# A change to a kernel

A Trainium2 kernel in Tile for eight cores. Each change is traced through the code before it is run; then its result is given, and at the end why.

## The inputs

From the reference program:

~~~python
kernel_name = 'mk_macaron_d1_jaxref_r8_4dd77e'
~~~

The reference program's inputs, by name, type and shape, before any split over the cores:

~~~text
L0_attn_x: bfloat16 [8, 512, 128]
L0_attn_w_q: bfloat16 [128, 128]
L0_attn_w_k: bfloat16 [128, 128]
L0_attn_w_v: bfloat16 [128, 128]
L0_attn_w_o: bfloat16 [128, 128]
L0_attn_rel_emb: bfloat16 [65, 8]
L0_ffn_Wg: bfloat16 [8, 128, 512]
L0_ffn_Wu: bfloat16 [8, 128, 512]
L0_ffn_Wd: bfloat16 [8, 512, 128]
~~~

## The kernel

This version passes the check below.

~~~python
from contextlib import nullcontext
import numpy as np
import ml_dtypes
import concourse.bass as bass
from concourse import mybir
ACT = mybir.ActivationFunctionType
ALU = mybir.AluOpType
BF = mybir.dt.bfloat16
F32 = mybir.dt.float32
I32 = mybir.dt.int32
L, C, H, D, E, F = 512, 128, 16, 8, 8, 512
NB = L // 128
HL = L // 2
def input_shard_spec():
    return {"L0_attn_x": (("core_a", "core_b", "hbm"), None, None)}
def _bf(a):
    return np.ascontiguousarray(a).astype(ml_dtypes.bfloat16)
def _consts():
    p = np.arange(128)
    d, j4, c4, h16 = p % 8, (p // 8) % 4, p // 32, p // 8
    inv = 1.0 / 10000.0 ** (np.arange(0, D, 2) / D)
    iv = inv[d // 2]
    angk = np.arange(L)[None, :] * iv[(p // 4) % 8][:, None]
    trigk = np.stack([np.cos(angk), np.sin(angk)], 1)
    qc = np.arange(128)
    pos = 16 * (qc // 4)[None, :] + 4 * c4[:, None] + (qc % 4)[None, :]
    angq = pos * iv[:, None]
    trigq = np.stack([np.cos(angq), np.sin(angq)], 1)
    trig = np.concatenate([trigq.reshape(128, 256), trigk.reshape(128, 1024)], 1)
    m4 = (j4[:, None] == np.arange(4)[None, :]) * 1.0
    sel = np.zeros((128, 4, 32))
    for c in range(4):
        for q in range(4):
            for dd in range(8):
                sel[32 * c + 8 * q + dd, c, dd] = 1.0
    p36 = np.zeros((128, 128))
    for i in range(4):
        for dd in range(8):
            p36[32 * i + dd, 8 * i + dd] = 1.0
        p36[32 * i + 8, 32 + i] = 1.0
    k, cc, bb, q4 = np.ogrid[0:128, 0:4, 0:8, 0:4]
    caus = (16 * bb + 4 * cc + q4 >= k) * 1.0
    a1 = np.zeros((128, 64))
    for j in range(32):
        a1[32 - j, j] += 1.0
        a1[0, j] -= 1.0
        a1[j + 1, 32 + j] += 1.0
        a1[0, 32 + j] -= 1.0
    same_d = d[:, None] == d[None, :]
    repq = np.stack([same_d & (c4[:, None] == c4[None, :]) & (j4[:, None] == j) for j in range(4)], 1) * 1.0
    cb = np.concatenate([sel.reshape(128, 128), p36, a1, repq.reshape(128, 512), caus.reshape(128, 128)], 1)
    return _bf(np.eye(128)), _bf(cb), m4.astype(np.float32), trig.astype(np.float32)
def kernel(tc, ins, outs):
    nc = tc.nc
    PE, DVE, SC, GP, SP = nc.tensor, nc.vector, nc.scalar, nc.gpsimd, nc.sync
    id_np, cb_np, cf_np, trig_np = _consts()
    id_d = nc.inline_tensor(id_np, name="cst_id")
    cb_d = nc.inline_tensor(cb_np, name="cst_bf")
    cf_d = nc.inline_tensor(cf_np, name="cst_f32")
    trig_d = nc.inline_tensor(trig_np, name="cst_trig")
    x_d = ins["L0_attn_x"]
    out_d = outs[0]
    WR = 272
    d_r = nc.dram_tensor("scr_r", [128 * WR], BF)
    d_t = nc.dram_tensor("scr_t", [128 * 1280], BF)
    d_j = nc.dram_tensor("scr_j", [256], BF)
    with tc.sbuf_pool(name="cst", bufs=1) as cst, tc.sbuf_pool(name="wrk", bufs=1) as wrk, tc.sbuf_pool(name="rot", bufs=3) as rot, tc.psum_pool(name="ps", bufs=1) as ps:
        x0 = cst.tile([128, NB, C], BF, name="x0")
        ident = cst.tile([128, 128], BF, name="ident")
        wg = cst.tile([128, E, F], BF, name="wg")
        wu = cst.tile([128, E, F], BF, name="wu")
        wd = cst.tile([128, E, 4, C], BF, name="wd")
        cb = cst.tile([128, cb_np.shape[1]], BF, name="cb")
        m4 = cst.tile([128, 4], F32, name="m4")
        trig = cst.tile([128, 1280], F32, name="trig")
        wqkvo = cst.tile([128, 4, C], BF, name="wqkvo")
        rel = cst.tile([33, D], BF, name="rel")
        rel0 = cst.tile([128, D], BF, name="rel0")
        zero = cst.tile([128, 1280], BF, name="zero")
        mhalf = cst.tile([128, 2], F32, name="mhalf")
        junk = cst.tile([128, 2], F32, name="junk")
        GP.memset(mhalf[:], -0.5)
        GP.memset(junk[:], 1.0)
        GP.tensor_tensor(junk[:, 0:1], junk[:, 0:1], mhalf[:, 0:1], ALU.pow)
        for hf in range(2):
            SP.dma_start(out=x0[:, 2 * hf:2 * hf + 2], in_=x_d[0, hf * HL:(hf + 1) * HL].rearrange("(p s) c -> p s c", s=2))
        SC.dma_start(out=ident[:], in_=id_d[:, :])
        def ld(eng, t, nm, e0, e1):
            if nm == "Wd":
                eng.dma_start(out=t[:, e0:e1], in_=ins["L0_ffn_Wd"][e0:e1].rearrange("e (p j) c -> p e j c", j=4))
            else:
                eng.dma_start(out=t[:, e0:e1], in_=ins["L0_ffn_" + nm][e0:e1].rearrange("e p f -> p e f"))
        ld(SP, wg, "Wg", 0, 1)
        ld(SC, wu, "Wu", 0, 1)
        ld(SC, wd, "Wd", 0, 1)
        ld(SP, wu, "Wu", 1, 2)
        for e0, e1 in ((1, 2), (2, 4), (4, 6), (6, 8)):
            ld(SP, wg, "Wg", e0, e1)
            if e0 > 1:
                ld(SP, wu, "Wu", e0, e1)
            ld(SP, wd, "Wd", e0, e1)
        SP.dma_start(out=rel[:], in_=ins["L0_attn_rel_emb"][0:33, :])
        for i, n in enumerate("qkvo"):
            SP.dma_start(out=wqkvo[:, i, :], in_=ins[f"L0_attn_w_{n}"][:, :])
        SP.dma_start(out=cb[:], in_=cb_d[:, :])
        SP.dma_start(out=m4[:], in_=cf_d[:, :])
        SP.dma_start(out=rel0[:], in_=ins["L0_attn_rel_emb"][0:1, :].to_broadcast([128, D]))
        SP.dma_start(out=trig[:], in_=trig_d[:, :])
        sel = cb[:, 0:128].rearrange("p (c r) -> p c r", c=4)
        p36, a1 = cb[:, 128:164], cb[:, 256:320]
        repq = cb[:, 320:832].rearrange("p (g m) -> p g m", g=4)
        caus = cb[:, 832:960].rearrange("p (c q) -> p c q", c=4)
        trigq = trig[:, 0:256].rearrange("p (t q) -> p t q", t=2)
        trigk = trig[:, 256:1280].rearrange("p (t l) -> p t l", t=2)
        wT = cst.tile([128, 6, C], BF, name="wT")
        rw = cst.tile([128, WR], BF, name="rw")
        tw = cst.tile([128, 1280], BF, name="tw")
        vs = cst.tile([128, NB, H, 32], BF, name="vs")
        warm = cst.tile([128, 8], F32, name="warm")
        DVE.memset(warm[:], 0.0)
        idle = cst.tile([128, 512], BF, name="idle")
        DVE.memset(idle[:], 0.0)
        SC.activation(warm[:], warm[:], ACT.Silu)
        def s_tile(nm):
            return ps.tile([128, 2, 512], F32, name=nm, tag="s", bufs=3)
        def y_tile(nm, tag, shape=(128, 512)):
            return ps.tile(list(shape), F32, name=nm, tag=tag, bufs=1)
        def ln_stats(xs, hf, nm):
            st = wrk.tile([128, 2, 6], F32, name=f"st{nm}")
            mv = wrk.tile([128, 2, 2], F32, name=f"mv{nm}")
            hv = wrk.tile([128, 2], F32, name=f"hv{nm}")
            rs = wrk.tile([128, 2], F32, name=f"rs{nm}")
            xh = wrk.tile([128, 2, C], BF, name=f"xh{nm}")
            for b in range(2):
                DVE.bn_stats(out=st[:, b], in_=xs[:, 2 * hf + b])
            for b in range(2):
                DVE.bn_aggr(out=mv[:, b], in_=st[:, b])
            DVE.tensor_scalar(hv[:], mv[:, :, 1], 1e-5, None, ALU.add)
            GP.tensor_tensor(rs[:], hv[:], mhalf[:], ALU.pow)
            for b in range(2):
                DVE.tensor_scalar(xh[:, b], xs[:, 2 * hf + b], mv[:, b, 0:1], rs[:, b:b + 1], ALU.subtract, ALU.mult)
            return xh
        def ln_transpose(xh, tp, xT, token_order):
            for b in range(2):
                PE.transpose(tp[:, b * 128:(b + 1) * 128], xh[:, b], ident[:])
            if token_order:
                DVE.tensor_copy(xT.rearrange("c (p s) -> c s p", s=2), tp[:, 0:HL].rearrange("c (s p) -> c s p", s=2))
            else:
                DVE.tensor_copy(xT, tp[:, 0:HL])
        def keep_clock(t, n):
            for _ in range(n):
                PE.matmul(t, lhsT=idle[:, 0:128], rhs=idle[:, 0:t.shape[-1]], start=True, stop=True, skip_group_check=True)
        chains = []
        def tick():
            for g in list(chains):
                if next(g, "end") == "end":
                    chains.remove(g)
        def drain():
            while chains:
                tick()
        def ffn_stream(xT, y, nm, depth=2):
            pend = []
            started = [False, False]
            left = [E * 4 * 2] * 2
            def down(depth):
                if len(pend) <= depth:
                    return
                h, e, js, hs = pend.pop(0)
                for jj, j in enumerate(js):
                    for hi, hf in enumerate(hs):
                        for b in range(2):
                            left[hf] -= 1
                            col = (jj * len(hs) + hi) * HL + b * 128
                            PE.matmul(y[hf][:, b * 128:(b + 1) * 128], lhsT=h[:, col:col + 128], rhs=wd[:, e, j], start=not started[hf], stop=left[hf] < 2, skip_group_check=True)
                            started[hf] = True
            def step(e, js, hs, alt=False):
                p = s_tile("p" + nm)
                for w, t in ((wg, 0), (wu, 1)):
                    for jj, j in enumerate(js):
                        n = len(hs) * HL
                        PE.matmul(p[:, t, jj * n:(jj + 1) * n], lhsT=w[:, e, j:512:4], rhs=xT[:, hs[0] * HL:hs[0] * HL + n], start=jj == 0, stop=True, skip_group_check=True)
                s = rot.tile([128, 512], BF, name="s" + nm, tag="fs")
                h = rot.tile([128, 512], BF, name="h" + nm, tag="fh", bufs=7)
                SC.activation(s[:], p[:, 0], ACT.Silu)
                if alt:
                    u = rot.tile([128, 512], BF, name="u" + nm, tag="fu")
                    SC.copy(out=u[:], in_=p[:, 1])
                    GP.tensor_tensor(h[:], u[:], s[:], ALU.mult)
                else:
                    DVE.tensor_tensor(h[:], p[:, 1], s[:], ALU.mult)
                pend.append((h, e, js, hs))
                down(depth)
            def flush():
                while pend:
                    down(0)
            return step, flush
        def prep_weights():
            wps = ps.tile([128, 4, C], BF, name="wps", tag="s", bufs=3)
            for i in range(4):
                PE.transpose(wps[:, i], wqkvo[:, i], ident[:])
            DVE.tensor_scalar(wT[:, 0], wps[:, 0], float(D) ** -0.5, None, ALU.mult)
            DVE.tensor_copy(wT[:, 2].rearrange("p (r g) -> p g r", g=4), wps[:, 1].rearrange("p (g r) -> p g r", g=4))
            DVE.tensor_copy(wT[:, 4:6], wps[:, 2:4])
            yield
            for k, g in ((0, 1), (2, 4)):
                src = wT[:, k].rearrange("p (a t g) -> p a t g", t=2, g=g)
                dst = wT[:, k + 1].rearrange("p (a t g) -> p a t g", t=2, g=g)
                GP.tensor_scalar(dst[:, :, 0], src[:, :, 1], -1.0, None, ALU.mult)
                GP.tensor_copy(dst[:, :, 1], src[:, :, 0])
            GP.memset(zero[:], 0.0)
            SP.dma_start(out=d_r[:].rearrange("(p f) -> p f", p=128), in_=zero[:, 0:WR])
            SP.dma_start(out=d_t[:].rearrange("(p f) -> p f", p=128), in_=zero[:])
            GP.memset(vs[:], 0.0)
            GP.memset(vs[:, :, :, D:D + 1], 1.0)
            yield
            relrep = wrk.tile([33, 16, D], BF, name="relrep")
            GP.tensor_copy(relrep[:], rel[:].unsqueeze(1).to_broadcast([33, 16, D]))
            pr = s_tile("pr")
            PE.matmul(pr[:, 0, 0:32], lhsT=relrep[:].rearrange("p a b -> p (a b)"), rhs=a1[0:33, 32:64], start=True, stop=True)
            PE.matmul(pr[0:32, 1, 0:D], lhsT=a1[0:33, 0:32], rhs=rel[:], start=True, stop=True)
            xr = wrk.tile([128, 32], BF, name="xr")
            DVE.tensor_copy(xr[:], pr[:, 0, 0:32])
            xj = wrk.tile([32, D], BF, name="xj")
            DVE.tensor_copy(xj[:], pr[0:32, 1, 0:D])
            SP.dma_start(out=d_j[:].rearrange("(j d) -> j d", d=D), in_=xj[:])
            SP.dma_start(out=bass.AP(d_r, 113, [[8 * WR + 1, 16], [WR, 8], [1, 32]]), in_=xr[:])
            SP.dma_start(out=bass.AP(d_t, 0, [[1288, 128], [1, 256]]), in_=bass.AP(d_j, 0, [[0, 128], [1, 256]]))
            SP.dma_start(out=rw[:], in_=d_r[:].rearrange("(p f) -> p f", p=128))
            SP.dma_start(out=tw[:], in_=d_t[:].rearrange("(p f) -> p f", p=128))
            yield
        qbd = [cst.tile([128, 4, 4, 64], BF, name=f"qbd{i}") for i in range(2)]
        qb4 = [cst.tile([128, 4, 4, 64], BF, name=f"qb4{i}") for i in range(2)]
        ktr = cst.tile([128, 4, L], BF, name="ktr")
        x1 = cst.tile([128, NB, C], F32, name="x1")
        x2 = cst.tile([128, NB, C], F32, name="x2")
        xTa = [cst.tile([128, HL], BF, name=f"xTa{i}") for i in range(2)]
        xTc = cst.tile([128, L], BF, name="xTc")
        def prep_attn(hf, tpb, pvb):
            t0 = hf * HL
            xh = ln_stats(x1, hf, f"n{hf}")
            for _ in range(1 if hf else 4):
                yield
            def idle(n):
                for _ in range(0 if hf else n):
                    yield
            ln_transpose(xh, tpb(), xTa[hf][:], True)
            yield
            xT = xTa[hf]
            xc = xT[:].rearrange("p (n c q) -> p c n q", c=4, q=4)
            pq = s_tile("pq")
            for t in range(2):
                for g in range(4):
                    for c in range(4):
                        PE.matmul(pq[32 * c:32 * c + 32, 0, (t * 4 + g) * 64:(t * 4 + g + 1) * 64], lhsT=wT[:, t, 32 * g:32 * g + 32], rhs=xc[:, c], start=t == 0 and g == 0, stop=True, skip_group_check=True)
            for t in range(2):
                PE.matmul(pq[:, 1, t * HL:(t + 1) * HL], lhsT=wT[:, 2 + t], rhs=xT[:], start=t == 0, stop=True, skip_group_check=True)
            kr = rot.tile([128, 2, HL], F32, name="kr", tag="kr", bufs=2)
            SC.copy(out=kr[:], in_=pq[:, 1].rearrange("p (t l) -> p t l", t=2))
            kT = rot.tile([128, HL], BF, name="kT", tag="kT", bufs=2)
            GP.tensor_tensor(kr[:], kr[:], trigk[:, :, t0:t0 + HL], ALU.mult)
            GP.tensor_tensor(kT[:], kr[:, 0], kr[:, 1], ALU.add)
            for c in range(4):
                SP.dma_start(out=ktr[32 * c:32 * c + 32, :, t0:t0 + HL], in_=kT[:])
            urgent = tc.high_priority if hf else nullcontext
            with urgent():
                tq = rot.tile([128, 2, 4, 64], F32, name="tq", tag="tk", bufs=2)
                for t in range(2):
                    DVE.tensor_tensor(tq[:, t], pq[:, 0, t * 256:(t + 1) * 256].rearrange("p (g q) -> p g q", g=4), trigq[:, t, hf * 64:hf * 64 + 64].unsqueeze(1).to_broadcast([128, 4, 64]), ALU.mult)
                qc = rot.tile([128, 4, 64], BF, name="qc", tag="qc", bufs=2)
                DVE.tensor_tensor(qc[:], tq[:, 0], tq[:, 1], ALU.add)
                for j in range(4):
                    DVE.tensor_scalar(qbd[hf][:, j], qc[:], m4[:, j:j + 1], None, ALU.mult)
            yield
            yield from idle(2)
            pb = s_tile("pb")
            for j in range(4):
                PE.matmul(pb[:, j // 2, (j % 2) * 256:(j % 2 + 1) * 256], lhsT=repq[:, j], rhs=qc[:].rearrange("p g q -> p (g q)"), start=j % 2 == 0, stop=True, skip_group_check=True)
            with urgent():
                DVE.tensor_tensor(
                    qb4[hf][:].rearrange("p j g (n q) -> p (j g n) q", q=4),
                    pb[:].rearrange("p a (m q) -> p (a m) q", q=4),
                    m4[:].unsqueeze(1).to_broadcast([128, 256, 4]),
                    ALU.mult,
                )
            yield
            pv = pvb()
            for b in range(2):
                PE.matmul(pv[:, b * 128:(b + 1) * 128], lhsT=xT[:, b * 128:(b + 1) * 128], rhs=wT[:, 4], start=b == 0, stop=True, skip_group_check=True)
            for b in range(2):
                DVE.tensor_tensor(vs[:, 2 * hf + b, :, 0:D], pv[:, b * 128:(b + 1) * 128].rearrange("p (h d) -> p h d", d=D), rel0[:].unsqueeze(1).to_broadcast([128, H, D]), ALU.add)
            yield
        def block_cols(qb, kb):
            return range(8) if kb == qb else (range(2) if kb == qb - 1 else ())
        def scores(qb, kb, St=None):
            pt = rot.tile([128, 4, H, 32], BF, name="pt", tag="pt", bufs=6)
            St = St or [s_tile("S"), s_tile("S")]
            score_sums(qb, kb, St)
            for pr in range(2):
                pc = pt[:, 2 * pr:2 * pr + 2]
                SC.activation(pc.rearrange("p c h q -> p c (h q)"), St[pr][:], ACT.Exp)
                if kb == qb:
                    (DVE if pr or qb == 3 else GP).tensor_tensor(pc, pc, caus[:, 2 * pr:2 * pr + 2].unsqueeze(2).to_broadcast([128, 2, H, 32]), ALU.mult)
            return pt
        def score_sums(qb, kb, St):
            hf, w = qb // 2, (qb % 2) * 32
            bs = block_cols(qb, kb)
            Sv = [St[c // 2][:, c % 2].rearrange("p (g j q) -> p g j q", g=4, j=4) for c in range(4)]
            for g in range(4):
                for c in range(4):
                    r = slice(32 * c, 32 * c + 32)
                    PE.matmul(Sv[c][:, g], lhsT=ktr[r, g, kb * 128:kb * 128 + 128], rhs=qbd[hf][r, :, g, w:w + 32], start=g == 0, stop=g == 3 and not bs, skip_group_check=True)
            for b in bs:
                c0 = (144 if kb == qb else 16) - 16 * b
                for c in range(4):
                    r = slice(32 * c, 32 * c + 32)
                    PE.matmul(Sv[c][:, :, :, 4 * b:4 * b + 4], lhsT=rw[r, c0:c0 + 128], rhs=qb4[hf][r, :, :, w + 4 * b:w + 4 * b + 4].rearrange("p j g q -> p g j q"), start=False, stop=b == bs[-1], skip_group_check=True)
        class Query:
            def __init__(self, qb, ctx=None, rb=None):
                self.qb = qb
                self.ctx = y_tile("ctx", "c", (128, 4, 128)) if ctx is None else ctx
                self.rb = rb
                self.rstart = [True] * 4
            def values(self, kb, pt):
                ctx = self.ctx
                for g in range(4):
                    for i in range(4):
                        h = 4 * g + i
                        PE.matmul(ctx[32 * i:32 * i + 32, g].rearrange("p (b c q) -> p c b q", c=4, q=4), lhsT=vs[:, kb, h], rhs=pt[:, :, h].rearrange("p c (b q) -> p c b q", q=4), start=kb == 0 and g == 0, stop=False, skip_group_check=True)
            def relative(self, kb, pt):
                qb = self.qb
                bs = block_cols(qb, kb)
                if bs and self.rb is None:
                    self.rb = y_tile("rb", "r", (128, 8, H, 4))
                for m in range(len(bs) * 4):
                    b, c = m // 4, m % 4
                    t0 = (4 * m + (0 if kb == qb else 128)) * D
                    PE.matmul(self.rb[32 * c:32 * c + 32, b], lhsT=tw[:, t0:t0 + 32], rhs=pt[:, c, :, 4 * b:4 * b + 4], start=self.rstart[c], stop=kb == qb, skip_group_check=True)
                    self.rstart[c] = False
            def finish(self):
                qb, ctx, rb = self.qb, self.ctx, self.rb
                mm = rot.tile([128, 8, H, 4], BF, name="mm", tag="mm", bufs=2)
                urgent = tc.high_priority if qb == 3 else nullcontext
                with urgent():
                    DVE.tensor_tensor(mm[:].rearrange("p b h q -> p (b h) q"), rb[:].rearrange("p b h q -> p (b h) q"), m4[:].unsqueeze(1).to_broadcast([128, 128, 4]), ALU.mult)
                yield
                for c in range(4):
                    for i in range(4):
                        PE.matmul(
                            ctx[32 * i:32 * i + 32].rearrange("p g (b c q) -> p g b c q", c=4, q=4)[:, :, :, c, :],
                            lhsT=sel[:, c],
                            rhs=mm[:].rearrange("p b (g i) q -> p i g b q", i=4)[:, i],
                            start=False, stop=c == 3, skip_group_check=True,
                        )
                cs = rot.tile([128, 512], BF, name="cs", tag="cs", bufs=3)
                with urgent():
                    DVE.tensor_copy(cs[:], ctx[:].rearrange("p g q -> p (g q)"))
                done[qb] = cs
        done = {}
        safe = cst.tile([128, 2, 8, 4], BF, name="safe")
        verdict = cst.tile([1, 1], I32, name="verdict")
        yo = [cst.tile([128, HL + 16 * (1 - hf)], BF, name=f"yo{hf}") for hf in range(2)]
        GP.memset(yo[0][:, HL:], 0.0)
        countf = cst.tile([1, 1], F32, name="countf")
        ones = cst.tile([128, 1], BF, name="ones")
        DVE.memset(ones[:], 1.0)
        def project(hf, la=None, tp=None):
            def idle(n):
                for _ in range(n if hf else 0):
                    yield
            guard = la is None
            if guard:
                la = ps.tile([128, 512], F32, name="la", tag="r", bufs=1)
            lv = la[:, 0:288].rearrange("p (k g m) -> p k g m", k=2, g=4)
            for k in range(2):
                for g in range(4):
                    PE.matmul(lv[:, k, g], lhsT=done[2 * hf + k][:, 128 * g:128 * g + 128], rhs=p36, start=k == 0 and g == 0, stop=True, skip_group_check=True)
            lsum = la[:, 0:288].rearrange("p (k m) -> p k m", m=36)[:, :, 32:36]
            if guard:
                low = rot.tile([128, 8, 4], F32, name="low", tag="low", bufs=2)
                DVE.tensor_scalar(low[:], lsum, 1e-25, None, ALU.is_ge)
                DVE.scalar_tensor_tensor(safe[:, hf], lsum, 1e25, low[:], ALU.is_le, ALU.mult)
            rl = rot.tile([128, 8, 4], F32, name="rl", tag="rl", bufs=2)
            DVE.reciprocal(rl[:], la[:, 0:288].rearrange("p (k m) -> p k m", m=36)[:, :, 32:36])
            cn = rot.tile([128, 2, C], BF, name="cn", tag="cn", bufs=2)
            DVE.tensor_tensor(cn[:].rearrange("p k (g i d) -> p (k g) i d", g=4, i=4), la[:, 0:288].rearrange("p (k m) -> p k m", m=36)[:, :, 0:32].rearrange("p k (i d) -> p k i d", i=4), rl[:].unsqueeze(3).to_broadcast([128, 8, 4, D]), ALU.mult)
            yield
            yield from idle(1)
            lt = la[:, 288:416].bitcast(BF)
            if hf and guard:
                PE.matmul(la[0:1, 416:480], lhsT=ones[:], rhs=safe[:].rearrange("p a b c -> p (a b c)"), start=False, stop=True, skip_group_check=True)
                DVE.tensor_reduce(out=countf[:], in_=la[0:1, 416:480], op=ALU.add, axis=mybir.AxisListType.X)
                DVE.tensor_scalar(yo[0][0:1, HL:HL + 1], countf[:], 64.0 * 128, None, ALU.is_ge)
            for k in range(2):
                PE.transpose(lt[:, 128 * k:128 * k + 128], cn[:, k], ident[:])
            ct = rot.tile([128, 2, 128], BF, name="ct", tag="ct", bufs=2)
            DVE.tensor_copy(ct[:].rearrange("p s j -> p j s"), lt.rearrange("p (j s) -> p j s", s=2))
            yield
            yield from idle(1)
            for s2 in range(2):
                PE.matmul(la[:, s2 * C:(s2 + 1) * C], lhsT=ct[:, s2], rhs=wT[:, 5], start=s2 == 0, stop=True, skip_group_check=True)
            DVE.tensor_tensor(x2[:, 2 * hf:2 * hf + 2].rearrange("p s c -> p (s c)"), la[:, 0:2 * C], x1[:, 2 * hf:2 * hf + 2].rearrange("p s c -> p (s c)"), ALU.add)
            xh = ln_stats(x2, hf, f"c{hf}")
            for _ in range(3 + 4 * hf):
                yield
            if guard:
                tp = ps.tile([128, 512], BF, name="tpc", tag="s" if hf == 0 else "r", bufs=3 if hf == 0 else 1)
            ln_transpose(xh, tp, xTc[:, hf * HL:(hf + 1) * HL], False)
        def attention_with_max():
            T0, T1, T2 = [s_tile("X") for _ in range(3)]
            tr = T2[:].rearrange("p a m -> p (a m)").bitcast(BF).rearrange("p (m k) -> p m k", k=128)
            bias = wrk.tile([128, 4, 32], F32, name="xbias")
            DVE.tensor_scalar(bias[:], caus, -1.0, 1e30, ALU.add, ALU.mult)
            for qb in range(NB):
                top = wrk.tile([128, 16], F32, name="xtop")
                for kb in range(qb + 1):
                    score_sums(qb, kb, [T0, T1])
                    for pr, t in enumerate((T0, T1)):
                        sb = rot.tile([128, 2, 512], BF, name="xsb", tag="xsb", bufs=2)
                        masked_sums(sb, t, bias, pr, kb == qb)
                        for c in range(2):
                            for m in range(4):
                                PE.transpose(tr[:, (2 * pr + c) * 4 + m], sb[:, c, m * 128:(m + 1) * 128], ident[:])
                    new = top if kb == 0 else wrk.tile([128, 16], F32, name="xnew")
                    DVE.tensor_reduce(out=new[:], in_=tr, op=ALU.max, axis=mybir.AxisListType.X)
                    if kb:
                        DVE.tensor_tensor(top[:], top[:], new[:], ALU.max)
                neg = wrk.tile([128, 16, 128], BF, name="xneg")
                DVE.tensor_scalar(neg[:], top[:].unsqueeze(2).to_broadcast([128, 16, 128]), -1.0, None, ALU.mult)
                Q = Query(qb, T2[:, 0].rearrange("p (g q) -> p g q", g=4), T2[:, 1].rearrange("p (b h q) -> p b h q", b=8, q=4))
                for kb in range(qb + 1):
                    score_sums(qb, kb, [T0, T1])
                    pt = rot.tile([128, 4, H, 32], BF, name="pt", tag="pt", bufs=6)
                    for pr, t in enumerate((T0, T1)):
                        for c in range(2):
                            for m in range(4):
                                PE.matmul(t[:, c, m * 128:(m + 1) * 128], lhsT=neg[:, (2 * pr + c) * 4 + m], rhs=ident[:], start=False, stop=m == 3, skip_group_check=True)
                        src = t
                        if kb == qb:
                            src = rot.tile([128, 2, 512], F32, name="xsf", tag="xsf", bufs=2)
                            masked_sums(src, t, bias, pr, True)
                        SC.activation(pt[:, 2 * pr:2 * pr + 2].rearrange("p c h q -> p c (h q)"), src[:], ACT.Exp)
                    Q.values(kb, pt)
                    Q.relative(kb, pt)
                for _ in Q.finish():
                    pass
                if qb % 2:
                    for _ in project(qb // 2, T2[:, 0], T2[:, 1].bitcast(BF)):
                        pass
        def masked_sums(out, t, bias, pr, diag):
            if diag:
                DVE.tensor_tensor(out[:].rearrange("p c (h q) -> p c h q", q=32), t[:].rearrange("p c (h q) -> p c h q", q=32), bias[:, 2 * pr:2 * pr + 2].unsqueeze(2).to_broadcast([128, 2, H, 32]), ALU.add)
            else:
                DVE.tensor_copy(out[:], t[:])
        def collect(hf, yo):
            every = cst.tile([128, 8, yo.shape[1]], BF, name=f"every{hf}")
            with tc.collective(replica_groups=[list(range(8))], shared_outs=[every[:]], sems=1) as cc:
                (recv,) = cc.sems
                cc.remote_dma_broadcast_einops(every[:], yo[:], remote_sem=recv, repeat="R p f -> S p R f")
                cc.wait_inc(recv, 16, acquire=[every[:]])
            for i in range(2):
                eng = (SP, SC if hf else SP)[i]
                eng.dma_start(out=out_d[4 * i:4 * i + 4, hf * HL:(hf + 1) * HL].rearrange("r (p s) c -> p r (s c)", s=2), in_=every[:, 4 * i:4 * i + 4, 0:HL])
            return every
        with tc.manual_schedule(engines={mybir.EngineType.Activation, mybir.EngineType.PE}):
            xT1 = cst.tile([128, L], BF, name="xT1")
            keep_clock(s_tile("warmup")[:, 0], 9)
            for hf in range(2):
                xh = ln_stats(x0, hf, f"a{hf}")
                if hf == 0:
                    tp = ps.tile([128, 512], BF, name="tp1", tag="s", bufs=3)
                    ln_transpose(xh, tp, xT1[:, 0:HL], False)
            y = [y_tile(f"y1{hf}", "cr"[hf]) for hf in range(2)]
            step, flush = ffn_stream(xT1, y, "a", 3)
            def evict(hf, dst, src):
                DVE.scalar_tensor_tensor(dst, y[hf][:, 0:HL], 0.5, src[:, 2 * hf:2 * hf + 2].rearrange("p b c -> p (b c)"), ALU.mult, ALU.add)
            def evict1(hf):
                evict(hf, x1[:, 2 * hf:2 * hf + 2].rearrange("p b c -> p (b c)"), x0)
            seq = [(e, j) for e in range(8) for j in range(0, 4, 2)]
            for n, (e, j) in enumerate(seq):
                if n == 13:
                    chains.append(prep_weights())
                step(e, [j, j + 1], [0])
                tick()
                if n == 0:
                    tp = ps.tile([128, 512], BF, name="tp1", tag="s", bufs=3)
                    ln_transpose(xh, tp, xT1[:, HL:L], False)
            for n, (e, j) in enumerate(seq):
                step(e, [j, j + 1], [1], alt=n in (1, 7, 9, 11))
                if n == 2:
                    evict1(0)
                    chains.append(prep_attn(0, lambda: y[0][:, HL:512].bitcast(BF), lambda: y[0][:, 0:HL]))
                if n >= 2:
                    tick()
            drain()
            units = [(qb, kb) for qb in range(NB) for kb in range(qb + 1)]
            qs, T, pts = {}, {}, []
            def S(n, St=None):
                pts.append(scores(*units[n], St))
            def CV(n):
                qb, kb = units[n]
                if kb == 0:
                    qs[qb] = Query(qb)
                qs[qb].values(kb, pts[n])
            def CR(n):
                qb, kb = units[n]
                qs[qb].relative(kb, pts[n])
                if kb == qb:
                    T[qb] = qs[qb].finish()
                    next(T[qb])
            def CC(n):
                CV(n)
                CR(n)
            def adv(g):
                next(g, None)
            flush()
            evict1(1)
            yb = y[1]
            P = prep_attn(1, lambda: yb[:, HL:512].bitcast(BF), lambda: s_tile("pv")[:, 0])
            adv(P)
            S(0)
            keep_clock(yb[:, HL:512], 6)
            S(1)
            keep_clock(yb[:, HL:512], 3)
            adv(P)
            St = [s_tile("S"), s_tile("S")]
            keep_clock(St[0][:, 0], 4)
            adv(P)
            S(2, St)
            CC(0)
            adv(P)
            S(3)
            S(4)
            adv(T[0])
            S(5)
            CC(1)
            CC(2)
            adv(P)
            S(6)
            adv(T[1])
            J = project(0)
            S(7)
            CC(3)
            adv(J)
            CV(4)
            adv(J)
            S(8)
            adv(J)
            CR(4)
            CC(5)
            S(9)
            adv(T[2])
            for _ in range(3):
                adv(J)
            y[0] = y_tile("y20", "c")
            step, flush = ffn_stream(xTc, y, "b", 4)
            for hf in range(2):
                if hf == 1:
                    drain()
                    y[1] = y_tile("y21", "r")
                for n, (e, j) in enumerate(seq):
                    step(e, [j, j + 1], [hf])
                    if hf == 0 and n == 0:
                        CC(6)
                        CC(7)
                    if hf == 0 and n == 1:
                        CC(8)
                        CC(9)
                    if hf == 0 and n == 3:
                        adv(T[3])
                        chains.append(project(1))
                    if hf or n > 4:
                        tick()
                    if hf == 1 and n == 5:
                        evict(0, yo[0][:, 0:HL], x2)
                        every = collect(0, yo[0])
                        DVE.tensor_reduce(out=verdict[:], in_=every[0:1, :, HL:HL + 1].rearrange("p r o -> p (r o)"), op=ALU.min, axis=mybir.AxisListType.X)
            flush()
            evict(1, yo[1][:], x2)
        collect(1, yo[1])
        all_safe = nc.values_load(verdict[:], skip_runtime_bounds_check_because="a 0/1 flag", min_val=0, max_val=1)
        with tc.If(all_safe < 1):
            attention_with_max()
            for hf in range(2):
                y[hf] = y_tile(f"y3{hf}", "cr"[hf])
            step, flush = ffn_stream(xTc, y, "d")
            for hf in range(2):
                for e, j in seq:
                    step(e, [j, j + 1], [hf])
            flush()
            for hf in range(2):
                evict(hf, yo[hf][:, 0:HL], x2)
                collect(hf, yo[hf])
~~~

## The check

Each version is built for the chip and then run in the instruction-level simulator with its race detector on. The run must end, and the outputs must be finite and agree with the reference within bounds. A version can fail by a data race, a semaphore race, a deadlock, NaN or inf, wrong values, a read of memory that it has not written, or a refusal by the build. The simulator fills memory that was never written with NaN and refuses most reads of bytes that still belong to an earlier tile. Tile gives a tile its slot at its first write; tiles of one tag take their slots in the order in which the code first writes them, while other ready work may be reordered; a deadlock over slots is found when the kernel is built. The race detector takes semaphore waits and drains, with what follows from them, as order. Queue order serves between TensorE's matmuls and transposes, except in the row-tile case below; on another engine it does not order a compute instruction's write after an earlier compute instruction's read, whatever the distance. It also counts as data races, when nothing orders them, two engines on one PSUM bank and 32-partition quadrant, reads included; two matmuls from different row tiles of one tiling mode into one bank and quadrant; and two Pool instructions in which different Q7 cores both read or both write the same 16 partitions, the cores being counted from each operand's start partition. A wait on an engine's compute instruction covers its earlier compute instructions. Most reads of SBUF or PSUM bytes last written under another tensor's name are refused, padding included.

## Change 1, to the kernel above

~~~diff
--- before.py
+++ after.py
@@ -10,6 +10,8 @@
 I32 = mybir.dt.int32
 L, C, H, D, E, F = 512, 128, 16, 8, 8, 512
 NB = L // 128
+FFN1B = ["silu", "silu_pool"] * 2 + ["silu"] * 9 + ["tanh", "tanh_pool", "tanh"]
+FFN2A = ["tanh", "tanh_pool"] * 4 + ["silu"] * 8
 HL = L // 2
 def input_shard_spec():
     return {"L0_attn_x": (("core_a", "core_b", "hbm"), None, None)}
@@ -128,15 +130,13 @@
         def ln_stats(xs, hf, nm):
             st = wrk.tile([128, 2, 6], F32, name=f"st{nm}")
             mv = wrk.tile([128, 2, 2], F32, name=f"mv{nm}")
-            hv = wrk.tile([128, 2], F32, name=f"hv{nm}")
             rs = wrk.tile([128, 2], F32, name=f"rs{nm}")
             xh = wrk.tile([128, 2, C], BF, name=f"xh{nm}")
             for b in range(2):
                 DVE.bn_stats(out=st[:, b], in_=xs[:, 2 * hf + b])
             for b in range(2):
                 DVE.bn_aggr(out=mv[:, b], in_=st[:, b])
-            DVE.tensor_scalar(hv[:], mv[:, :, 1], 1e-5, None, ALU.add)
-            GP.tensor_tensor(rs[:], hv[:], mhalf[:], ALU.pow)
+            GP.tensor_scalar(rs[:], mv[:, :, 1], 1e-5, -0.5, ALU.add, ALU.pow)
             for b in range(2):
                 DVE.tensor_scalar(xh[:, b], xs[:, 2 * hf + b], mv[:, b, 0:1], rs[:, b:b + 1], ALU.subtract, ALU.mult)
             return xh
@@ -173,7 +173,7 @@
                             col = (jj * len(hs) + hi) * HL + b * 128
                             PE.matmul(y[hf][:, b * 128:(b + 1) * 128], lhsT=h[:, col:col + 128], rhs=wd[:, e, j], start=not started[hf], stop=left[hf] < 2, skip_group_check=True)
                             started[hf] = True
-            def step(e, js, hs, alt=False):
+            def step(e, js, hs, mode="silu"):
                 p = s_tile("p" + nm)
                 for w, t in ((wg, 0), (wu, 1)):
                     for jj, j in enumerate(js):
@@ -181,13 +181,21 @@
                         PE.matmul(p[:, t, jj * n:(jj + 1) * n], lhsT=w[:, e, j:512:4], rhs=xT[:, hs[0] * HL:hs[0] * HL + n], start=jj == 0, stop=True, skip_group_check=True)
                 s = rot.tile([128, 512], BF, name="s" + nm, tag="fs")
                 h = rot.tile([128, 512], BF, name="h" + nm, tag="fh", bufs=7)
-                SC.activation(s[:], p[:, 0], ACT.Silu)
-                if alt:
+                if mode[0] == "s":
+                    SC.activation(s[:], p[:, 0], ACT.Silu)
+                else:
+                    t = rot.tile([128, 512], F32, name="t" + nm, tag="ft")
+                    SC.activation(t[:], p[:, 0], ACT.Tanh, scale=0.5)
+                    DVE.scalar_tensor_tensor(s[:], t[:], 1.0, p[:, 0], ALU.add, ALU.mult)
+                half = 1.0 if mode[0] == "s" else 0.5
+                if mode.endswith("pool"):
                     u = rot.tile([128, 512], BF, name="u" + nm, tag="fu")
-                    SC.copy(out=u[:], in_=p[:, 1])
+                    SC.activation(u[:], p[:, 1], ACT.Copy, scale=half)
                     GP.tensor_tensor(h[:], u[:], s[:], ALU.mult)
+                elif mode[0] == "s":
+                    DVE.tensor_tensor(h[:], p[:, 1], s[:], ALU.mult)
                 else:
-                    DVE.tensor_tensor(h[:], p[:, 1], s[:], ALU.mult)
+                    DVE.scalar_tensor_tensor(h[:], p[:, 1], half, s[:], ALU.mult, ALU.mult)
                 pend.append((h, e, js, hs))
                 down(depth)
             def flush():
@@ -237,13 +245,15 @@
         xTc = cst.tile([128, L], BF, name="xTc")
         def prep_attn(hf, tpb, pvb):
             t0 = hf * HL
-            xh = ln_stats(x1, hf, f"n{hf}")
-            for _ in range(1 if hf else 4):
+            with tc.high_priority():
+                xh = ln_stats(x1, hf, f"n{hf}")
+            for _ in range(1 if hf else 3):
                 yield
             def idle(n):
                 for _ in range(0 if hf else n):
                     yield
-            ln_transpose(xh, tpb(), xTa[hf][:], True)
+            with tc.high_priority():
+                ln_transpose(xh, tpb(), xTa[hf][:], True)
             yield
             xT = xTa[hf]
             xc = xT[:].rearrange("p (n c q) -> p c n q", c=4, q=4)
@@ -261,7 +271,7 @@
             GP.tensor_tensor(kT[:], kr[:, 0], kr[:, 1], ALU.add)
             for c in range(4):
                 SP.dma_start(out=ktr[32 * c:32 * c + 32, :, t0:t0 + HL], in_=kT[:])
-            urgent = tc.high_priority if hf else nullcontext
+            urgent = tc.high_priority
             with urgent():
                 tq = rot.tile([128, 2, 4, 64], F32, name="tq", tag="tk", bufs=2)
                 for t in range(2):
@@ -271,7 +281,7 @@
                 for j in range(4):
                     DVE.tensor_scalar(qbd[hf][:, j], qc[:], m4[:, j:j + 1], None, ALU.mult)
             yield
-            yield from idle(2)
+            yield from idle(1)
             pb = s_tile("pb")
             for j in range(4):
                 PE.matmul(pb[:, j // 2, (j % 2) * 256:(j % 2 + 1) * 256], lhsT=repq[:, j], rhs=qc[:].rearrange("p g q -> p (g q)"), start=j % 2 == 0, stop=True, skip_group_check=True)
@@ -292,14 +302,14 @@
         def block_cols(qb, kb):
             return range(8) if kb == qb else (range(2) if kb == qb - 1 else ())
         def scores(qb, kb, St=None):
-            pt = rot.tile([128, 4, H, 32], BF, name="pt", tag="pt", bufs=6)
+            pt = rot.tile([128, 4, H, 32], BF, name="pt", tag="pt", bufs=8)
             St = St or [s_tile("S"), s_tile("S")]
             score_sums(qb, kb, St)
             for pr in range(2):
                 pc = pt[:, 2 * pr:2 * pr + 2]
                 SC.activation(pc.rearrange("p c h q -> p c (h q)"), St[pr][:], ACT.Exp)
                 if kb == qb:
-                    (DVE if pr or qb == 3 else GP).tensor_tensor(pc, pc, caus[:, 2 * pr:2 * pr + 2].unsqueeze(2).to_broadcast([128, 2, H, 32]), ALU.mult)
+                    (DVE if pr or qb % 2 else GP).tensor_tensor(pc, pc, caus[:, 2 * pr:2 * pr + 2].unsqueeze(2).to_broadcast([128, 2, H, 32]), ALU.mult)
             return pt
         def score_sums(qb, kb, St):
             hf, w = qb // 2, (qb % 2) * 32
@@ -317,10 +327,12 @@
         class Query:
             def __init__(self, qb, ctx=None, rb=None):
                 self.qb = qb
-                self.ctx = y_tile("ctx", "c", (128, 4, 128)) if ctx is None else ctx
+                self.ctx = ctx
                 self.rb = rb
                 self.rstart = [True] * 4
             def values(self, kb, pt):
+                if self.ctx is None:
+                    self.ctx = y_tile("ctx", "c", (128, 4, 128))
                 ctx = self.ctx
                 for g in range(4):
                     for i in range(4):
@@ -330,19 +342,20 @@
                 qb = self.qb
                 bs = block_cols(qb, kb)
                 if bs and self.rb is None:
-                    self.rb = y_tile("rb", "r", (128, 8, H, 4))
+                    self.rb = y_tile("rb", "rc"[qb // 2], (128, 8, H, 4))
                 for m in range(len(bs) * 4):
                     b, c = m // 4, m % 4
                     t0 = (4 * m + (0 if kb == qb else 128)) * D
                     PE.matmul(self.rb[32 * c:32 * c + 32, b], lhsT=tw[:, t0:t0 + 32], rhs=pt[:, c, :, 4 * b:4 * b + 4], start=self.rstart[c], stop=kb == qb, skip_group_check=True)
                     self.rstart[c] = False
             def finish(self):
-                qb, ctx, rb = self.qb, self.ctx, self.rb
+                qb, rb = self.qb, self.rb
                 mm = rot.tile([128, 8, H, 4], BF, name="mm", tag="mm", bufs=2)
-                urgent = tc.high_priority if qb == 3 else nullcontext
+                urgent = tc.high_priority if qb % 2 else nullcontext
                 with urgent():
                     DVE.tensor_tensor(mm[:].rearrange("p b h q -> p (b h) q"), rb[:].rearrange("p b h q -> p (b h) q"), m4[:].unsqueeze(1).to_broadcast([128, 128, 4]), ALU.mult)
                 yield
+                ctx = self.ctx
                 for c in range(4):
                     for i in range(4):
                         PE.matmul(
@@ -369,7 +382,7 @@
                     yield
             guard = la is None
             if guard:
-                la = ps.tile([128, 512], F32, name="la", tag="r", bufs=1)
+                la = ps.tile([128, 512], F32, name="la", tag="rc"[hf], bufs=1)
             lv = la[:, 0:288].rearrange("p (k g m) -> p k g m", k=2, g=4)
             for k in range(2):
                 for g in range(4):
@@ -403,7 +416,7 @@
             for _ in range(3 + 4 * hf):
                 yield
             if guard:
-                tp = ps.tile([128, 512], BF, name="tpc", tag="s" if hf == 0 else "r", bufs=3 if hf == 0 else 1)
+                tp = ps.tile([128, 512], BF, name="tpc", tag="s" if hf == 0 else "c", bufs=3 if hf == 0 else 1)
             ln_transpose(xh, tp, xTc[:, hf * HL:(hf + 1) * HL], False)
         def attention_with_max():
             T0, T1, T2 = [s_tile("X") for _ in range(3)]
@@ -429,7 +442,7 @@
                 Q = Query(qb, T2[:, 0].rearrange("p (g q) -> p g q", g=4), T2[:, 1].rearrange("p (b h q) -> p b h q", b=8, q=4))
                 for kb in range(qb + 1):
                     score_sums(qb, kb, [T0, T1])
-                    pt = rot.tile([128, 4, H, 32], BF, name="pt", tag="pt", bufs=6)
+                    pt = rot.tile([128, 4, H, 32], BF, name="pt", tag="pt", bufs=8)
                     for pr, t in enumerate((T0, T1)):
                         for c in range(2):
                             for m in range(4):
@@ -484,91 +497,81 @@
                 if n == 0:
                     tp = ps.tile([128, 512], BF, name="tp1", tag="s", bufs=3)
                     ln_transpose(xh, tp, xT1[:, HL:L], False)
+            units = [(qb, kb) for qb in range(NB) for kb in range(qb + 1)]
+            qs, T, pts = {}, {}, []
+            def S(n):
+                pts.append(scores(*units[n]))
+            def CV(n):
+                qb, kb = units[n]
+                query(qb).values(kb, pts[n])
+            def query(qb):
+                if qb not in qs:
+                    qs[qb] = Query(qb)
+                return qs[qb]
+            def CR(n):
+                qb, kb = units[n]
+                query(qb).relative(kb, pts[n])
+                if kb == qb:
+                    T[qb] = qs[qb].finish()
+                    next(T[qb])
+            def adv(g):
+                next(g, None)
             for n, (e, j) in enumerate(seq):
-                step(e, [j, j + 1], [1], alt=n in (1, 7, 9, 11))
+                step(e, [j, j + 1], [1], FFN1B[n])
                 if n == 2:
                     evict1(0)
                     chains.append(prep_attn(0, lambda: y[0][:, HL:512].bitcast(BF), lambda: y[0][:, 0:HL]))
                 if n >= 2:
                     tick()
-            drain()
-            units = [(qb, kb) for qb in range(NB) for kb in range(qb + 1)]
-            qs, T, pts = {}, {}, []
-            def S(n, St=None):
-                pts.append(scores(*units[n], St))
-            def CV(n):
-                qb, kb = units[n]
-                if kb == 0:
-                    qs[qb] = Query(qb)
-                qs[qb].values(kb, pts[n])
-            def CR(n):
-                qb, kb = units[n]
-                qs[qb].relative(kb, pts[n])
-                if kb == qb:
-                    T[qb] = qs[qb].finish()
-                    next(T[qb])
-            def CC(n):
-                CV(n)
-                CR(n)
-            def adv(g):
-                next(g, None)
+                if n == 12:
+                    drain()
+                    S(0)
+                if n == 13:
+                    S(1)
+            CV(0)
             flush()
-            evict1(1)
-            yb = y[1]
-            P = prep_attn(1, lambda: yb[:, HL:512].bitcast(BF), lambda: s_tile("pv")[:, 0])
+            with tc.high_priority():
+                evict1(1)
+            P = prep_attn(1, lambda: s_tile("tpb")[:, 0].bitcast(BF), lambda: s_tile("pv")[:, 0])
             adv(P)
-            S(0)
-            keep_clock(yb[:, HL:512], 6)
-            S(1)
-            keep_clock(yb[:, HL:512], 3)
+            S(2)
+            CR(0)
+            adv(T[0])
+            CR(1)
             adv(P)
-            St = [s_tile("S"), s_tile("S")]
-            keep_clock(St[0][:, 0], 4)
+            CV(1)
+            CV(2)
+            CR(2)
             adv(P)
-            S(2, St)
-            CC(0)
-            adv(P)
-            S(3)
-            S(4)
-            adv(T[0])
-            S(5)
-            CC(1)
-            CC(2)
-            adv(P)
-            S(6)
             adv(T[1])
             J = project(0)
-            S(7)
-            CC(3)
             adv(J)
-            CV(4)
+            adv(P)
             adv(J)
-            S(8)
+            adv(P)
             adv(J)
-            CR(4)
-            CC(5)
-            S(9)
-            adv(T[2])
+            S(3)
             for _ in range(3):
                 adv(J)
-            y[0] = y_tile("y20", "c")
+            y[0] = y_tile("y20", "r")
             step, flush = ffn_stream(xTc, y, "b", 4)
+            after = {
+                0: [lambda: S(4)], 1: [lambda: S(5)], 3: [lambda: CR(4), lambda: CR(5), lambda: S(6)],
+                4: [lambda: CV(3), lambda: CV(4), lambda: CV(5), lambda: adv(T[2])], 5: [lambda: S(7)], 6: [lambda: S(8)], 7: [lambda: S(9)],
+                9: [lambda: CR(8), lambda: CR(9)], 10: [lambda: CV(6), lambda: CV(7), lambda: CV(8), lambda: CV(9), lambda: adv(T[3])],
+            }
             for hf in range(2):
                 if hf == 1:
                     drain()
-                    y[1] = y_tile("y21", "r")
+                    y[1] = y_tile("y21", "c")
                 for n, (e, j) in enumerate(seq):
-                    step(e, [j, j + 1], [hf])
-                    if hf == 0 and n == 0:
-                        CC(6)
-                        CC(7)
-                    if hf == 0 and n == 1:
-                        CC(8)
-                        CC(9)
-                    if hf == 0 and n == 3:
-                        adv(T[3])
-                        chains.append(project(1))
-                    if hf or n > 4:
+                    step(e, [j, j + 1], [hf], "silu" if hf else FFN2A[n])
+                    if hf == 0:
+                        for f in after.get(n, ()):
+                            f()
+                        if n == 11:
+                            chains.append(project(1))
+                    if hf or n > 10:
                         tick()
                     if hf == 1 and n == 5:
                         evict(0, yo[0][:, 0:HL], x2)
~~~

### Trace

1. Diff in order.
- Two mode lists, FFN1B and FFN2A.
- `ln_stats` drops `hv` and puts add and pow into one `GP.tensor_scalar`.
- `step` takes `mode`; new tag "ft" (F32, 3 bufs), a tanh form, and `ACT.Copy` with a scale.
- `prep_attn`: `tc.high_priority` added, idles shortened.
- `pt` goes from 6 to 8 bufs; the mask engine choice changes.
- `Query` makes `ctx` lazily; `rb` takes tag "rc"[qb // 2]; `finish` reads `ctx` after its yield.
- `project`: `la` goes to "rc"[hf], the second `tpc` to "c".
- The main sequence is rewritten; y20 moves to "r", y21 to "c"; `keep_clock` calls after the warm-up are gone.

2. List lengths. FFN1B is 4 + 9 + 3 = 16 and FFN2A is 8 + 8 = 16. `seq` is 8 x 2 = 16. Every `FFN1B[n]` and `FFN2A[n]` exists.

3. `GP.tensor_scalar(rs[:], mv[:, :, 1], 1e-5, -0.5, ALU.add, ALU.pow)` computes (var + 1e-5)^-0.5, as before. `mv` is fp32 in SBUF, written by both `bn_aggr` calls; Pool touches no PSUM. Pool pow was already in use as `tensor_tensor`, and Pool `tensor_scalar` with an immediate is in `prep_weights`. The Trainium skill does not list which ALU ops Pool takes, which leaves a small residue.

4. Is the tanh arithmetic right? t = tanh(g/2); `s` = (t + 1.0) * g = 2 silu(g). "tanh": h = (p1 * 0.5) * s = p1 silu(g). "tanh_pool": u = 0.5 p1, h = u * s, equal. "silu_pool": half = 1.0. The values agree. Operands: the first `scalar_tensor_tensor` has `t` in SBUF and `p[:, 0]` in PSUM; the second has `p[:, 1]` and SBUF `s`. The Trainium skill's PSUM page allows one PSUM tensor input for VectorE, and each has one. Pool sees only `u`, `s`, `h`. The loop variable `t` is rebound only after the matmul loop ends.

5. PSUM collisions inside a step. ScalarE reads bank `p[:, 0]` for Tanh, and VectorE reads the same bank afterwards; it needs `t`, so it waits for Tanh. ScalarE's Copy reads `p[:, 1]`, which VectorE does not read in pool modes. In silu mode the two engines read different banks. Ordered.

6. Does `prep_attn(0)` finish before S(0)? Appended and first ticked at n=2: stats, yields at n=2, 3, 4; transpose n=5; pq, `ktr`, `qbd` n=6; idle n=7; pb n=8; pv, `vs` n=9; end n=10. `prep_weights` ran its segments at n=13, 14, 15 of the first half, so `wT` and `rw` are issued earlier in the code. `drain()` at n=12 finds nothing left, then S(0) and S(1) read `ktr` columns 0:128 and hf 0 queries. All writers precede.

7. P's trips. adv 1: stats; adv 2 (after CR(1)): transpose into `tpb`; adv 3 (after CR(2)): pq, `ktr` 256:512, `qbd[1]`; adv 4: pb, `qb4[1]`; adv 5: pv, `vs` 2 and 3. S(3) = (2,0), the first user of `qbd[1]`, comes after adv 5. S(2) = (1,1) needs keys 128:256, from hf 0. `tpb` is [128, 1024] in BF and 256 columns are used.

8. Tag "c" in code order: y10, ctx0 (CV(0)), ctx1 (CV(1)), rb2 (CR(4)), ctx2 (CV(3)), rb3 (CR(8)), ctx3 (CV(6)), la1, tpc1, y21. Does each release precede the next first write?
- y10's last read is the `vs` add at n=9; CV(0) comes after the loop.
- ctx0 is copied to `cs` in adv(T[0]), before CV(1).
- ctx1 is copied in adv(T[1]), before CR(4).
- rb2 is read by `mm` in CR(5) at n=3; CV(3) is at n=4.
- ctx2 is copied in adv(T[2]) at n=4; CR(8) is at n=9.
- rb3 is read in CR(9); CV(6) is at n=10.
- ctx3 is copied by adv(T[3]) at n=10; la1 starts at n=11.
- la1's last read is the x2 add at n=15; tpc1 is written in `drain()`, then y21.
No cycle among them.

9. Tag "r": y11, rb0, rb1, la0, y20. `flush()` ends y11's matmuls, `evict1(1)` reads it, CR(0) writes rb0; CR(0)'s `mm` frees it for CR(1); CR(2)'s `mm` frees rb1 for la0; the x2 add of project(0) frees la0 for y20. CV(0) before `flush()` writes "c", while the flush writes "r": separate banks.

10. `finish` with a late `ctx`. T[2] is made at n=3, when `qs[2].ctx` is None; `ctx = self.ctx` runs only at adv(T[2]) in n=4, after CV(3), which set it. T[3] likewise after CV(6). T[0] and T[1] have ctx set by CV(0) and CV(1).

11. Start bits. rb2's first writer is CR(4): b=0, c=0..3 with `rstart[c]` True, so each quadrant is cleared before anything accumulates. CR(3) has no columns and is skipped harmlessly. CR(5) covers all 8 b. ctx starts at kb == 0, g == 0 for each i, and CV(3), CV(6) run first in their queries. The sums are sound despite bank reuse.

12. `pt` with 8 slots: S(8) and S(9) need two releases; pt0 and pt1 were consumed by CV and CR before S(3). Live at n=7: 6..9 only. "fh" has 7 slots against at most 5 pending. "ft" and "fs" free within their own step.

13. Tag "s" has 3 slots. PE and ScalarE keep code order, and each tile's readers are emitted before any later PE write depends on them, for example S(4)'s Exp before step 1's second reuse. Score row tiles c go to separate banks (c // 2, c % 2), and reuse waits on Exp. Raised priority on VectorE work moves only ready instructions. `ln_transpose` also puts PE transposes under it inside `manual_schedule`; how that combines is not in the printed lines.

14. project(1): ticks n=11 to 15, then `drain()` finishes 6 more yields and writes xTc's second half before hf 1's first step. done[2] and done[3] exist by n=10. evict(0) at hf 1, n=5: 6 pushed with 4 pending, so y20 is complete.

15. Space: `pt` adds 8 KiB and "ft" 6 KiB. Weights are 24 KiB, other constants roughly 50, rotating tiles roughly 80; far below 208 KiB. Fallback passes explicit ctx and rb, and uses the "c" and "r" slots after y20 and y21 are evicted.

16. Weighing: nothing found fails. The riskiest new access is rb2 and ctx2 taking turns on the one "c" bank; it is closed by `next(T[qb])` issuing the `mm` read before CV(3), and by `ctx = self.ctx` after the yield. Residual doubts are Pool pow as a `tensor_scalar` op and priority on PE transposes. The forecast is a pass.

Verdict before the run: it passes the check (chance of passing: 83 in 100).

### Result

The version was refused by the build.

~~~text
AssertionError: tensor_scalar on nc.gpsimd: op0=add and op1=pow must each be one of bypass, add, subtract, mult, max, min, is_equal, is_gt, is_ge, is_le, is_lt, the Pool engine's TENSOR_SCALAR op set (neuron-cc: NCC_IXCG966 "Instruction engine check failed (Pool)"; a bit-vector op pair is a Vector-engine-only form there, NCC_IBIR766). not_equal and the bit-vector ops run on nc.vector.tensor_scalar; divide, pow, mod and abs_max on neither engine's tensor_scalar
~~~

## Trying a fix

The message refuses `tensor_scalar` on `nc.gpsimd` with op0=add and op1=pow, because pow is outside the Pool engine's TENSOR_SCALAR op set. The line is `GP.tensor_scalar(rs[:], mv[:, :, 1], 1e-5, -0.5, ALU.add, ALU.pow)`, put into `ln_stats` by the change; its op0 is in the set and its op1 is not. Step 3 met this line, took pow in `tensor_tensor` and `tensor_scalar` in `prep_weights` as support, and left the pair as a residue. The repair can supply the power through `tensor_tensor` with `mhalf`, the form that the passing kernel uses. VectorE's `tensor_scalar` would not serve, since the message excludes pow there too. The add may stay on Pool, so `hv` and its VectorE instruction stay removed. No other printed `tensor_scalar` uses pow.

~~~diff
--- before.py
+++ after.py
@@ -137,5 +137,6 @@
             for b in range(2):
                 DVE.bn_aggr(out=mv[:, b], in_=st[:, b])
-            GP.tensor_scalar(rs[:], mv[:, :, 1], 1e-5, -0.5, ALU.add, ALU.pow)
+            GP.tensor_scalar(rs[:], mv[:, :, 1], 1e-5, None, ALU.add)
+            GP.tensor_tensor(rs[:], rs[:], mhalf[:], ALU.pow)
             for b in range(2):
                 DVE.tensor_scalar(xh[:, b], xs[:, 2 * hf + b], mv[:, b, 0:1], rs[:, b:b + 1], ALU.subtract, ALU.mult)
~~~

Add alone is in the listed set, and the `junk` line already runs an in-place Pool pow through `tensor_tensor`. `rs` and `mhalf` are both [128, 2] fp32, so the value is again (var + 1e-5)^-0.5. Both Pool instructions start at partition 0, so each Q7 core keeps its own partitions, and Tile orders the read of `rs` after its write. No space is added. The main risk is a second fault in the rewritten schedule, which the early refusal kept from being tested. Chance of passing: 80 in 100.

The patched version passed the check.

The run confirms that the split form builds and that the rest of change 1 passes the check; it was not run on a chip. The patch cures the fault: the refused form is gone and the value is the same. It gives up the fusion into one Pool instruction, but the add stays on Pool and `hv` stays removed. The printed code shows no other place to mend.

## Why change 1 failed

Both ops of a Pool `tensor_scalar` have to come from that instruction's own op set, a rule that the message itself supplies. The arithmetic was right; only the instruction form is refused, before any ordering or value is tested. The kernel before the change was protected by its split: `DVE.tensor_scalar` did the add, and the power stood on Pool only as a `tensor_tensor`, with the exponent as a tensor of -0.5.

On a chip. The build refuses this version, so no program exists and nothing reaches a chip.

The trace in hindsight. Step 3 went wrong. It quoted the right line and then let two separate precedents stand for their combination. The Pool `tensor_scalar` in `prep_weights` uses `ALU.mult`, and the Pool power in use was a `tensor_tensor`, so neither shows `pow` as a `tensor_scalar` op. Step 16 kept the doubt as a residue while forecasting a pass.

The printed code held a hint: the passing kernel built a whole `mhalf` tile of -0.5 and a separate `hv` to reach `pow` through `tensor_tensor`, a detour that a scalar form would make needless. That raises the suspicion; the list of allowed ops is only in the message.

Step 15 holds on its growth: 8 KiB for `pt` (two slots of 4 KiB) and 6 KiB for "ft" recount correctly. The second doubt of step 16, priority on PE transposes, concerns lines that stand unchanged in the patched version, which passed.

To carry over. When a change fuses two instructions into one form, check each ALU op against the op set of that instruction on that engine; here `pow` passing in a Pool `tensor_tensor` said nothing about `pow` in a Pool `tensor_scalar`.
